# A change to a kernel

A Trainium2 kernel in raw Bass. Each change is traced through the code before it is run; then its result is given, and at the end why.

## The inputs

From the reference program:

~~~python
kernel_name = 'mk_cond_seq_d4_seqx_r8_f69d2c'
~~~

The reference program's inputs, by name, type and shape:

~~~text
x: float32 [64, 32, 128]
condB_safetyscore: float32 [64]
itok_B_6_14: int32 [64]
itok_B_0_7: int32 [64]
condB_theta: float32 [64]
condB_phi: float32 [64]
L0_cond_U: float32 [128, 32]
L0_cond_V: float32 [128, 32]
L0_cond_safety_bias: float32 [128]
L0_cond_gate_w1: float32 [32, 128]
L0_cond_gate_b1: float32 [32]
L0_cond_gate_w2: float32 [1, 32]
L0_cond_gate_b2: float32 [1]
L0_cond_resp_w: float32 [128, 32]
L0_cond_resp_b: float32 [128]
L1_cond_ln_g: float32 [128]
L1_cond_ln_b: float32 [128]
L1_cond_subj_emb: float32 [32, 64]
L1_cond_hyp_w1: float32 [64, 128]
L1_cond_hyp_b1: float32 [128]
L1_cond_hyp_w2: float32 [128, 128]
L1_cond_hyp_b2: float32 [128]
L1_cond_sty_w1: float32 [128, 64]
L1_cond_sty_b1: float32 [64]
L1_cond_sty_w2: float32 [64, 256]
L1_cond_sty_b2: float32 [256]
L1_cond_router_w: float32 [128, 8]
L1_cond_exp_w1: float32 [8, 128, 512]
L1_cond_exp_b1: float32 [8, 512]
L1_cond_exp_w2: float32 [8, 512, 128]
L1_cond_exp_b2: float32 [8, 128]
L2_cond_Wi: float32 [8, 128, 512]
L2_cond_bi: float32 [8, 512]
L2_cond_Wo: float32 [8, 512, 128]
L2_cond_bo: float32 [8, 128]
L2_cond_gamma: float32 [8, 128]
L2_cond_beta: float32 [8, 128]
~~~

## The kernel

This version passes the check below. Parts that the changes do not touch are left out, as marked.

~~~python
import concourse.bass as bass
from concourse import mybir
from contextlib import ExitStack
F32, BF16, I32 = mybir.dt.float32, mybir.dt.bfloat16, mybir.dt.int32
ALU, ACT, AX = mybir.AluOpType, mybir.ActivationFunctionType, mybir.AxisListType
P = 128
D = 128
NS, T = 64, 32
NT = NS * T
TILES = NT // P
SPT = P // T
GT = 4
GROUPS = TILES // GT
GW = GT * P
SPG = GT * SPT
R = 32
E = 8
FF = 512
FC = FF // P
SUBJ, SE, SH = 32, 64, 128
NB1 = 2 * TILES + E - 1
NB2 = (NS + E * (SPT - 1)) // SPT
LAG = 3
RING = 4
XW = D + 12
C_SLOT, C_GATE, C_COS, C_SIN = D, D + 2, D + 4, D + 8
EPS_GS, EPS_LN, EPS_T, EPS_SP, EPS_L2 = 1e-8, 1e-5, 1e-8, 1e-8, 1e-12
PI = 3.141592653589793
PI2_HI, PI2_LO = 6.28125, 2 * PI - 6.28125
ROUND = 12582912.0
def cond_seq_kernel(nc, x, score, ids1, ids2, theta, phi, U, V, safety_bias, gate_w1, gate_b1, gate_w2,
# ... lines 32 to 35 left out
    with ctx:
        def sb(name, shape, dt=F32):
            return ctx.enter_context(nc.sbuf_tensor(name, shape, dt))
        def sem(name):
            return ctx.enter_context(nc.semaphore(name))
        w1 = sb("w1", [P, E, FF])
        w2 = sb("w2", [P, E, FC, D])
        wo = sb("wo", [P, E, FC, D])
        b1c = sb("b1c", [P, E, FC])
        bic = sb("bic", [P, E, FC])
        brow = sb("brow", [E * FC, 2, P])
        b2r = sb("b2r", [P, E, D])
        bor = sb("bor", [P, E, D])
        g2r = sb("g2r", [P, E, D])
        be2r = sb("be2r", [P, E, D])
        Q = sb("Q", [P, 2, R])
# ... lines 52 to 66 left out
        ident = sb("ident", [P, P])
        tri = sb("tri", [P, P], BF16)
        ones = sb("ones", [P, P], BF16)
        onesrow = sb("onesrow", [1, P])
# ... lines 71 to 81 left out
        pidx = sb("pidx", [P, 1])
# ... lines 83 to 91 left out
        X = tiles_of(big[:, 0:NT])
        xT = big[:, NT:2 * NT]
        x1r = sb("x1r", [P, TILES, XW])
# ... lines 95 to 98 left out
        hdram = nc.dram_tensor("h_rows", [NT, D], F32).ap()
        xdram = nc.dram_tensor("x1_rows", [NT, XW], F32).ap()
        edram = nc.dram_tensor("expert_rows", [NB1 * P, D], F32).ap()
# ... lines 102 to 122 left out
        M = sb("M", [D, D])
# ... lines 124 to 144 left out
        bexf = sb("bexf", [P, NB1])
        bexi = sb("bexi", [P, NB1], I32)
# ... lines 147 to 170 left out
        bex2f = sb("bex2f", [P, NB2])
        bex2i = sb("bex2i", [P, NB2], I32)
# ... lines 173 to 180 left out
        ws = sb("ws", [P, RING, FF])
        hid = sb("hid", [P, 2, FC, P])
        es = sb("es", [P, 2, D])
        xg = sb("xg", [P, NB2, XW])
        eg = big[:, 0:NB2 * 2 * D].rearrange("p (j k d) -> p j k d", k=2, d=D)
        x2a = sb("x2a", [P, D])
        x2, x2b, rr = (sb(n, [P, RING, D]) for n in ("x2", "x2b", "rr"))
        st2, mv2 = sb("st2", [P, 6]), sb("mv2", [P, RING, 2])
        ve2, rs2 = sb("ve2", [P, RING]), sb("rs2", [P, RING])
        yn = sb("yn", [P, D])
# ... lines 191 to 195 left out
        ps = [ctx.enter_context(nc.psum_tensor(f"bank{i}", [P, 512], F32)) for i in range(8)]
        def vec(v, n=P):
            return v.rearrange("(p o) -> p o", o=1)
        SMALL = [(gw1[:], gate_w1), (rw[:], resp_w), (gb2[:], gate_b2.partition_broadcast(NS)),
# ... lines 200 to 206 left out
                 (col[:, c_hb1:c_hb1 + 1], vec(hyp_b1)), (col[:, c_hb2:c_hb2 + 1], vec(hyp_b2)),
                 (col[0:SH // 2, c_sb1:c_sb1 + 1], vec(sty_b1)),
                 (col[:, c_sg:c_sg + 1], vec(sty_b2[0:D])), (col[:, c_sbt:c_sbt + 1], vec(sty_b2[D:2 * D]))]
        ROWS = [(brow[:, 0, :], exp_b1.rearrange("e (c p) -> (e c) p", p=P)),
                (brow[:, 1, :], bi.rearrange("e (c p) -> (e c) p", p=P)),
                (b2r[:], exp_b2.partition_broadcast(P)), (bor[:], bo.partition_broadcast(P)),
                (g2r[:], gamma2.partition_broadcast(P)), (be2r[:], beta2.partition_broadcast(P))]
        IOTAS = [(pidx[:], [[0, 1]], 0, 1), (pidxi[:], [[0, 1]], 0, 1), (io128[:], [[1, P]], 0, 0),
                 (tileio[:], [[1, TILES], [0, 2]], 0, 0), (down8[:], [[0, TILES], [-1, E]], E, 0),
                 (iob[:], [[1, NB1]], 0, 0), (bstep[:], [[P, TILES]], 0, 0), (sstep[:], [[SPT, TILES]], 0, 0),
                 (qio[:], [[1, SPT], [0, T]], 0, 0), (io88[:], [[1, SPT], [SPT, NB2]], 0, 0),
                 (tokv[:], [[0, T]], 0, T), (sback[:], [[0, 1]], -NS, 1)]
        GS_MASKS, GS_A2, GS_ANGLES, GS_RANK2, GS_BIAS, GS_MAP2 = 12, 14, 15, 23, 26, 28
        GS_BUSY = 7
        N_SMALL, N_ROWS, N_CONST, N_SIDE = len(SMALL), len(ROWS), 16 + len(IOTAS), TILES + 6
        (ld_uv, ld_x, ld_small, ld_w1, ld_w2, ld_wo, ld_rows, consts, act_own, dve_own, gs_dots, gs_norm,
         q_ready, xt_ps, xt_sb, pooled_ps, sid_ready, side_ps, side_sb, crow_ready, fold_ps, fold_sb,
         style_exp, z_exp, str_in, str_ps, resp_ps, x1_ready, var_ready, std_ready, nmr_ready, h0_ready,
         h0T_ps, hT_raw, hT_centred, sq_ready, tvar_ready, tstd_ready, h_ready, logit_ps, hrow_ps,
         hrow_sb, h_stored, logit_shift, logit_exp, onehots, rank_ps, places, eqb_ready, tok_lo, map_in,
         map_ps, map_ready, a2_ready, rank2_ps, oh88_ready, map2_ps, map2_ready, ang_ready, trig_ready,
         trigt_ready, trig_ps, x_row_ready, bias_ps, bias_ready, x_stored, row_T_ps, row_T_sb, ws_ready,
         up_ps, hidA_sb, hidB_sb, down_ps, es_ready, x2_ready, xT2_ps, xT2_sb, up2_ps, hid2_sb, down2_ps,
         ve2_ready, rs2_ready, yo_ready, c_x2a, c_x2, b_rr, b_stats, b_aggr, n_yn, n_yg, n_yb, n_rot) = map(sem, """
         ld_uv ld_x ld_small ld_w1 ld_w2 ld_wo ld_rows consts act_own dve_own gs_dots gs_norm q_ready
         xt_ps xt_sb pooled_ps sid_ready side_ps side_sb crow_ready fold_ps fold_sb style_exp z_exp
         str_in str_ps resp_ps x1_ready var_ready std_ready nmr_ready h0_ready h0T_ps hT_raw hT_centred
         sq_ready tvar_ready tstd_ready h_ready logit_ps hrow_ps hrow_sb h_stored logit_shift logit_exp
         onehots rank_ps places eqb_ready tok_lo map_in map_ps map_ready a2_ready rank2_ps oh88_ready
         map2_ps map2_ready ang_ready trig_ready trigt_ready trig_ps x_row_ready bias_ps bias_ready
         x_stored row_T_ps row_T_sb ws_ready up_ps hidA_sb hidB_sb down_ps es_ready x2_ready xT2_ps
         xT2_sb up2_ps hid2_sb down2_ps ve2_ready rs2_ready yo_ready c_x2a c_x2 b_rr b_stats b_aggr n_yn
         n_yg n_yb n_rot""".split())
        gs_step = [sem(f"gs_step_{m}") for m in "UV"]
        hg_ready = [sem(f"hg_ready{i}") for i in range(2)]
        es_stored = [sem(f"es_stored{i}") for i in range(2)]
        xg_ready = [sem(f"xg_ready{i}") for i in range(2)]
        eg_ready = [sem(f"eg_ready{i}") for i in range(2)]
        wi_ready = [sem(f"wi_ready{i}") for i in range(RING)]
        yo_stored = [sem(f"yo_stored{i}") for i in range(2)]
        block = ctx.enter_context(nc.Block())
        def early(j, n):
            return isinstance(j, int) and j < n
        def blocks(eng, n, head, tail, step):
            assert head % RING == 0 and (n - tail - head) % RING == 0
            for j in range(head):
                step(j, j % RING)
            with eng.Fori(head // RING, (n - tail) // RING) as i:
                for r in range(RING):
                    step(RING * i + r, r)
            for j in range(n - tail, n):
                step(j, j % RING)
        def g128(t, g):
            return t[:, g * GT:(g + 1) * GT]
        @block.sync
        def _(sp):
            sp.dma_start(Q[:, 0, :], U).then_inc(ld_uv, 16)
            sp.dma_start(Q[:, 1, :], V).then_inc(ld_uv, 16)
            sp.dma_start(X, x.rearrange("(i s) t d -> (s t) i d", s=SPT)).then_inc(ld_x, 16)
            for dst, src in SMALL:
                sp.dma_start(dst, src).then_inc(ld_small, 16)
            sp.dma_start(w1[:], exp_w1.rearrange("e d f -> d e f")).then_inc(ld_w1, 16)
            sp.dma_start(w2[:], exp_w2.rearrange("e (c p) d -> p e c d", p=P)).then_inc(ld_w2, 16)
            for dst, src in ROWS:
                sp.dma_start(dst, src).then_inc(ld_rows, 16)
            sp.dma_start(wo[:], Wo.rearrange("e (c p) d -> p e c d", p=P)).then_inc(ld_wo, 16)
            for g in range(GROUPS):
                sp.wait_ge(hrow_sb, g + 1)
                sp.dma_start(hdram[g * GW:(g + 1) * GW, :].rearrange("(i p) d -> p i d", p=P),
                             g128(hrow, g)).then_inc(h_stored, 16)
            sp.wait_ge(x_row_ready, 1)
            sp.dma_start(xdram.rearrange("(i p) d -> p i d", p=P), x1r[:]).then_inc(x_stored, 16)
            def store(b, r):
                sp.wait_ge(es_ready, b + 1)
                sp.dma_start(edram[bass.ds(b * P, P), :], es[:, r % 2, :]).then_inc(es_stored[r % 2], 16)
            blocks(sp, NB1, 0, NB1 % RING, store)
            def weights2(j, r):
                e = sp.value_load(bex2i[0:1, bass.ds(j, 1)], min_val=0, max_val=E - 1)
                if not early(j, RING):
                    sp.wait_ge(up2_ps, j - RING + 1)
                sp.dma_start(ws[:, r, :], Wi[bass.ds(e, 1), :, :].rearrange("e d f -> (e d) f")).then_inc(wi_ready[r], 16)
            def samples_out(j, r):
                _, places_ = nc.values_load_multi_w_load_instructions(
                    samp[0:1, bass.ds(SPT * j, SPT)], engines=[mybir.EngineType.SP])
                sp.wait_ge(yo_ready, j + 1)
                for q in range(SPT):
                    sp.dma_start(out[bass.ds(places_[q], 1), :, :].rearrange("s t d -> (s t) d"),
                                 yo[q * T:(q + 1) * T, r % 2, :], bounds_check="skip_entire_dma").then_inc(yo_stored[r % 2], 16)
# ... lines 295 to 297 left out
            def step2(j, r):
                if not early(j, LAG):
                    samples_out(j - LAG, (r - LAG) % RING)
                if not (isinstance(j, int) and j + RING >= NB2):
                    weights2(j + RING, r)
# ... lines 303 to 308 left out
            def const(ins):
                count[0] += 1
                ins.then_inc(consts, 1)
                pool.wait_ge(consts, count[0])
# ... lines 313 to 342 left out
            def power(i):
                two = slice(2 * i % RING, 2 * i % RING + 2)
                pool.wait_ge(ve2_ready, 2 * i + 2)
                pool.tensor_tensor(rs2[:, two], ve2[:, two], mhalf[:, 0:2], ALU.pow).then_inc(rs2_ready, 2)
            def gather_x(j):
                if j == 0:
                    pool.wait_ge(x_stored, 16)
                    pool.wait_ge(map2_ready, 1)
                if j >= 2:
                    pool.wait_ge(xg_ready[j % 2], 16 * (j // 2))
                pool.indirect_dma_start(
                    out=xg[:, j, :], out_offset=None, in_=xdram,
                    in_offset=bass.IndirectOffsetOnAxis(ap=map2[:, j:j + 1], axis=0)).then_inc(xg_ready[j % 2], 16)
# ... lines 356 to 369 left out
            def gather_e(j):
                if j >= 2:
                    pool.wait_ge(eg_ready[j % 2], 32 * (j // 2))
                for k in range(2):
                    pool.indirect_dma_start(
                        out=eg[:, j, k, :], out_offset=None, in_=edram,
                        in_offset=bass.IndirectOffsetOnAxis(
                            ap=xg[:, j, C_SLOT + k:C_SLOT + k + 1].bitcast(I32), axis=0)).then_inc(eg_ready[j % 2], 16)
# ... lines 378 to 384 left out
        def _(act):
            def token_std(g):
                ss = slice(g * SPG, (g + 1) * SPG)
                act.wait_ge(tvar_ready, g + 1)
                act.activation(trs[:, ss], tve[:, ss], ACT.Sqrt).then_inc(tstd_ready, 1)
            def layer_norm(g):
                act.wait_ge(nmr_ready, g + 1)
                for t in range(g * GT, (g + 1) * GT):
                    last = act.activation(h0[:, t, :], x1r[:, t, 0:D], ACT.Identity, bias=nmr[:, t:t + 1],
                                          scale=rstd[:, t:t + 1])
                last.then_inc(h0_ready, 1)
                act.wait_ge(h0T_ps, g + 1)
                act.activation(hT[:, g * GW:(g + 1) * GW], ps[4 + g % 2][:], ACT.Identity,
                               bias=col[:, c_lnb:c_lnb + 1], scale=col[:, c_lng:c_lng + 1]).then_inc(hT_raw, 1)
# ... lines 399 to 459 left out
            act.activation(rex[:], rsh[:], ACT.Exp).then_inc(logit_exp, 1)
            def hidden(b, r):
                u = r % 2
                e = act.value_load(bexi[0:1, bass.ds(b, 1)], min_val=0, max_val=E - 1)
                act.wait_ge(up_ps, b + 1)
                if not early(b, 2):
                    act.wait_ge(down_ps, b - 1)
                for c in range(FC // 2):
                    last = act.activation(hid[:, u, c, :], ps[2 + u][:, c * P:(c + 1) * P], ACT.Relu,
                                          bias=b1c[:, bass.ds(e, 1), c])
                last.then_inc(hidA_sb, 1)
            act.wait_ge(bias_ready, 1)
            act.wait_ge(places, 1)
            blocks(act, NB1, RING, NB1 % RING, hidden)
            def columns2(j, r):
                act.wait_ge(xT2_ps, j + 1)
                act.activation(hgT[:, r % 2, :], ps[r % 2][:, 0:P], ACT.Copy).then_inc(xT2_sb, 1)
            def hidden2(j, r):
                u = r % 2
                e = act.value_load(bex2i[0:1, bass.ds(j, 1)], min_val=0, max_val=E - 1)
                act.wait_ge(up2_ps, j + 1)
                if not early(j, 2):
                    act.wait_ge(down2_ps, j - 1)
                for c in range(FC):
                    last = act.activation(hid[:, u, c, :], ps[2 + 2 * (c // 2) + u][:, c % 2 * P:(c % 2 + 1) * P], ACT.Gelu,
                                          bias=bic[:, bass.ds(e, 1), c])
                last.then_inc(hid2_sb, 1)
            def step2(j, r):
                hidden2(j, r)
                if not (isinstance(j, int) and j + 2 >= NB2):
                    columns2(j + 2, r + 2)
# ... lines 491 to 495 left out
        def _(pe):
# ... lines 497 to 529 left out
            for i in range(R):
# ... lines 531 to 543 left out
                if i == GS_RANK2:
                    pe.wait_ge(a2_ready, 1)
                    mm(ps[3][0:NS, 0:E], tri[0:NS, 0:NS], a2[:], start=True, stop=True)
                    mm(ps[3][:, E:2 * E], ones[0:NS, :], a2[:], start=True, stop=True).then_inc(rank2_ps, 1)
                if i == GS_BIAS:
                    pe.wait_ge(ld_rows, 16 * N_ROWS)
                    for k in range(2):
                        last = pe.transpose(ps[6][:, (2 + k) * P:(2 + k) * P + E * FC], brow[:, k, :], ident[0:E * FC, 0:E * FC])
                    last.then_inc(bias_ps, 1)
                if i == GS_MAP2:
                    pe.wait_ge(oh88_ready, 1)
                    for q in range(SPT):
# ... lines 556 to 602 left out
            pe.wait_ge(onehots, 1)
            mm(ps[3][:, 0:P], tri[:], both[:].rearrange("p i e -> p (i e)"), start=True, stop=True)
            mm(ps[3][:, P:2 * P], ones[:], both[:].rearrange("p i e -> p (i e)"), start=True, stop=True).then_inc(rank_ps, 1)
            pe.wait_ge(map_in, 1)
            pe.wait_ge(tok_lo, 1)
            for n in range(2 * TILES):
                last = mm(ps[1][:, 0:2 * NB1], ohp[:, n, :], tokb[:, n, :, :].rearrange("p k b -> p (k b)"),
                          start=(n == 0), stop=(n == 2 * TILES - 1))
            last.then_inc(map_ps, 1)
            def rows_T(b, r):
                pe.wait_ge(hg_ready[r % 2], 16 * (b // 2 + 1) if isinstance(b, int) else 8 * (b - r % 2) + 16)
                if not early(b, 2):
                    pe.wait_ge(row_T_sb, b - 1)
                pe.transpose(ps[r % 2][:, 0:P], hg[:, r % 2, :], ident[:]).then_inc(row_T_ps, 1)
            def up_product(u, w):
                for c in range(FC):
                    last = mm(ps[2 + 2 * (c // 2) + u][:, c % 2 * P:(c % 2 + 1) * P], ws[:, w, c * P:(c + 1) * P],
                              hgT[:, u, :], start=True, stop=True)
                return last
            def up(b, r):
                pe.wait_ge(row_T_sb, b + 1)
                pe.wait_ge(ws_ready, b + 1)
                if not early(b, 2):
                    pe.wait_ge(hidA_sb, b - 1)
                    pe.wait_ge(hidB_sb, b - 1)
                up_product(r % 2, r % RING).then_inc(up_ps, 1)
            def down(b, r):
                u = r % 2
                e = pe.value_load(bexi[0:1, bass.ds(b, 1)], min_val=0, max_val=E - 1)
                pe.wait_ge(hidA_sb, b + 1)
                pe.wait_ge(hidB_sb, b + 1)
                if not early(b, 2):
                    pe.wait_ge(es_ready, b - 1)
                for c in range(FC):
                    last = mm(ps[6 + u][:, 0:D], hid[:, u, c, :], w2[:, bass.ds(e, 1), c, :], start=(c == 0), stop=(c == FC - 1))
                last.then_inc(down_ps, 1)
            def step1(b, r):
                if not (isinstance(b, int) and b + 2 >= NB1):
                    rows_T(b + 2, r + 2)
                if not (isinstance(b, int) and b + 1 >= NB1):
                    up(b + 1, r + 1)
                down(b, r)
# ... lines 645 to 649 left out
            def rows_T2(j, r):
                pe.wait_ge(x2_ready, j + 1)
                if not early(j, 2):
                    pe.wait_ge(xT2_sb, j - 1)
                pe.transpose(ps[r % 2][:, 0:P], x2[:, r % RING, :], ident[:]).then_inc(xT2_ps, 1)
            def up2(j, r):
                pe.wait_ge(xT2_sb, j + 1)
                pe.wait_ge(wi_ready[r % RING], 16 * (j // RING + 1) if isinstance(j, int) else 4 * (j - r % RING) + 16)
                if not early(j, 2):
                    pe.wait_ge(hid2_sb, j - 1)
                up_product(r % 2, r % RING).then_inc(up2_ps, 1)
            def down2(j, r):
                u = r % 2
                e = pe.value_load(bex2i[0:1, bass.ds(j, 1)], min_val=0, max_val=E - 1)
                pe.wait_ge(hid2_sb, j + 1)
                if not early(j, 2):
                    pe.wait_ge(b_rr, j - 1)
                for c in range(FC):
                    last = mm(ps[6 + u][:, 0:D], hid[:, u, c, :], wo[:, bass.ds(e, 1), c, :], start=(c == 0), stop=(c == FC - 1))
                last.then_inc(down2_ps, 1)
            def step2(j, r):
                if not (isinstance(j, int) and j + 2 >= NB2):
                    rows_T2(j + 2, r + 2)
                if not (isinstance(j, int) and j + 1 >= NB2):
                    up2(j + 1, r + 1)
                down2(j, r)
# ... lines 676 to 682 left out
        def _(dve):
            count = [0]
            def link(ins):
                count[0] += 1
                ins.then_inc(dve_own, 1)
                dve.wait_ge(dve_own, count[0])
            def masks():
                dve.wait_ge(consts, N_CONST)
                dve.wait_ge(ld_small, 16 * N_SMALL)
                link(dve.tensor_scalar(smodi[:], pidxi[0:NS, :], SPT - 1, None, ALU.bitwise_and))
                link(dve.tensor_scalar(pmodi[:], pidxi[:], T - 1, None, ALU.bitwise_and))
                link(dve.tensor_copy(smodf[:], smodi[:]))
                link(dve.tensor_copy(pmod[:], pmodi[:]))
                link(dve.tensor_scalar(smod[:], qio[:], smodf[:], None, ALU.is_equal))
                link(dve.tensor_copy(idf[:], id1[:]))
                dve.tensor_scalar(sid[:], idf[:], pidx[0:SUBJ, :], None, ALU.is_equal).then_inc(sid_ready, 1)
                link(dve.tensor_add(crow[:], biasrow[:, 0, :], biasrow[:, 1, :]))
                dve.tensor_copy(crow4[:], crow[:].unsqueeze(1).to_broadcast([1, GT, D])).then_inc(crow_ready, 1)
            def blocks_of(counts, steps, cmp, n, upto, before):
                link(dve.tensor_tensor(cmp[:], counts.unsqueeze(2).to_broadcast([P, E, TILES]),
                                       steps[:].unsqueeze(1).to_broadcast([P, E, TILES]), ALU.is_gt))
                link(dve.tensor_reduce(n[:], cmp[:], AX.X, ALU.add))
                link(dve.tensor_tensor_scan(upto[:], ones8[:], n[:], 0.0, ALU.mult, ALU.add))
                link(dve.tensor_tensor(before[:], upto[:], n[:], ALU.subtract))
            def expert_of_block(cmp, upto, asfloat, asint, n):
                link(dve.tensor_tensor(cmp[:], iob[:, 0:n].unsqueeze(2).to_broadcast([P, n, E]),
                                       upto[:].unsqueeze(1).to_broadcast([P, n, E]), ALU.is_ge))
                link(dve.tensor_reduce(asfloat[:], cmp[:], AX.X, ALU.add))
                return dve.tensor_scalar_min(asint[:], asfloat[:], float(E - 1))
            two = slice(0, 2)
            def turns():
                link(dve.tensor_scalar(angk[:, two], smp[:, 1:3], 1.0 / (2 * PI), ROUND, ALU.mult, ALU.add))
                link(dve.tensor_scalar_add(angk[:, two], angk[:, two], -ROUND))
                link(dve.scalar_tensor_tensor(ang[:, two], angk[:, two], -PI2_HI, smp[:, 1:3], ALU.mult, ALU.add))
            def reduced():
                link(dve.scalar_tensor_tensor(angr[:, two], angk[:, two], -PI2_LO, ang[:, two], ALU.mult, ALU.add))
                link(dve.tensor_scalar_add(angr[:, 2:4], angr[:, two], PI / 2))
                link(dve.tensor_scalar(angk[:], angr[:], PI, -2 * PI, ALU.is_gt, ALU.mult))
            def clamped():
                link(dve.tensor_tensor(ang[:], angr[:], angk[:], ALU.add))
                dve.tensor_scalar(angw[:], ang[:], 3.1415925, -3.1415925, ALU.min, ALU.max).then_inc(ang_ready, 1)
            ANGLES = [turns, reduced, clamped]
            dve.wait_ge(ld_uv, 32)
            for i in range(R):
# ... lines 727 to 753 left out
                elif i == GS_RANK2 + 2:
                    link(dve.tensor_tensor(a2f[:], a2f[:], slot2e[:], ALU.mult))
                    link(dve.tensor_reduce(slot2[:], a2f[:], AX.X, ALU.add))
                    dve.tensor_scalar(oh88[:], io88[:], slot2[:], None, ALU.is_equal).then_inc(oh88_ready, 1)
                elif i == GS_BIAS:
                    dve.wait_ge(bias_ps, 1)
                    for k, t in enumerate((b1c, bic)):
                        last = dve.tensor_copy(t[:].rearrange("p e c -> p (e c)"), ps[6][:, (2 + k) * P:(2 + k) * P + E * FC])
                    last.then_inc(bias_ready, 1)
                elif i == GS_MAP2:
                    dve.wait_ge(map2_ps, 1)
                    dve.tensor_scalar(samp[:], ps[3][0:1, P:P + NB2 * SPT], float(NS), None, ALU.add)
                    dve.tensor_scalar(map2[:], ps[3][:, NB2:2 * NB2], pmod[:], None, ALU.add).then_inc(map2_ready, 1)
            dve.wait_ge(fold_ps, 1)
            dve.tensor_copy(fold[:, 0, 0:R], ps[0][0:R, 0:R])
# ... lines 769 to 798 left out
            def shift_of(g):
                dve.wait_ge(std_ready, g + 1)
                link(dve.reciprocal(g128(rstd, g), g128(rs, g)))
                dve.scalar_tensor_tensor(g128(nmr, g), g128(mv, g)[:, :, 0], -1.0, g128(rstd, g), ALU.mult,
                                         ALU.mult).then_inc(nmr_ready, 1)
# ... lines 804 to 815 left out
            def over_tokens(g):
                return hT[:, g * GW:(g + 1) * GW].rearrange("p (s t) -> p s t", t=T), slice(g * SPG, (g + 1) * SPG)
            def spread(t, ss):
                return t[:, ss].unsqueeze(2).to_broadcast([P, SPG, T])
# ... lines 820 to 840 left out
            def wide(t):
                return t[:].unsqueeze(2).to_broadcast([P, TILES, E])
# ... lines 843 to 866 left out
            link(dve.tensor_tensor_scan(flat(incl), flat(segm), flat(tot), 0.0, ALU.mult, ALU.add))
            blocks_of(incl[:, :, TILES - 1], bstep, cmp8, nb, cb, cbe)
            expert_of_block(cmpb, cb, bexf, bexi, NB1).then_inc(places, 1)
            link(dve.tensor_tensor(texc[:], incl[:], tot[:], ALU.subtract))
            link(dve.scalar_tensor_tensor(tbase[:], cbe[:].unsqueeze(2).to_broadcast([P, E, TILES]), float(P), texc[:],
                                          ALU.mult, ALU.add))
            link(dve.tensor_tensor(slots[:], ps[3][:, 0:P].rearrange("p (i e) -> p i e", e=E),
# ... lines 874 to 894 left out
            dve.scalar_tensor_tensor(map1[:], hilo[:, 0, :], float(P), hilo[:, 1, :], ALU.mult, ALU.add).then_inc(map_ready, 1)
            def expert(table, b):
                return dve.value_load(table[0:1, bass.ds(b, 1)], min_val=0, max_val=E - 1)
            def weights(b, r):
                e = expert(bexi, b)
                if not early(b, RING):
                    dve.wait_ge(up_ps, b - RING + 1)
                dve.tensor_copy(ws[:, r % RING, :], w1[:, bass.ds(e, 1), :]).then_inc(ws_ready, 1)
            def columns(b, r):
                dve.wait_ge(row_T_ps, b + 1)
                if not early(b, 2):
                    dve.wait_ge(up_ps, b - 1)
                dve.tensor_copy(hgT[:, r % 2, :], ps[r % 2][:, 0:P]).then_inc(row_T_sb, 1)
            def hidden(b, r):
                u = r % 2
                e = expert(bexi, b)
                dve.wait_ge(up_ps, b + 1)
                if not early(b, 2):
                    dve.wait_ge(down_ps, b - 1)
                for c in range(FC // 2, FC):
                    last = dve.tensor_scalar(hid[:, u, c, :], ps[4 + u][:, (c - FC // 2) * P:(c - FC // 2 + 1) * P],
                                             b1c[:, bass.ds(e, 1), c], 0.0, ALU.add, ALU.max)
                last.then_inc(hidB_sb, 1)
            def rows_out(b, r):
                u = r % 2
                e = expert(bexi, b)
                dve.wait_ge(down_ps, b + 1)
                if not early(b, 2):
                    dve.wait_ge(es_stored[u], 16 * (b // 2) if isinstance(b, int) else 8 * (b - u))
                dve.tensor_tensor(es[:, u, :], ps[6 + u][:, 0:D], row_of(b2r, e), ALU.add).then_inc(es_ready, 1)
            def row_of(t, e):
                return t[:, bass.ds(e, 1), :].rearrange("p o d -> p (o d)")
            def step1(b, r):
                if not (isinstance(b, int) and b + 2 >= NB1):
                    weights(b + 2, r + 2)
                    columns(b + 2, r + 2)
                if not (isinstance(b, int) and b + 1 >= NB1):
                    hidden(b + 1, r + 1)
                rows_out(b, r)
            dve.wait_ge(ld_w1, 16)
            dve.wait_ge(ld_rows, 16 * N_ROWS)
            weights(0, 0)
            columns(0, 0)
            weights(1, 1)
            columns(1, 1)
            hidden(0, 0)
            blocks(dve, NB1, RING, NB1 % RING, step1)
            def of_block(j, a, b):
                return xg[:, bass.ds(j, 1), a:b].rearrange("p o c -> p (o c)")
            def wait2(s_, j):
                dve.wait_ge(s_, j + 1)
            def step2(j, r):
# ... lines 947 to 951 left out
                if norm:
                    en = expert(bex2i, n)
                    wait2(rs2_ready, n)
                    dve.tensor_scalar(yn[:], rr[:, rn, :], mv2[:, rn, 0:1], rs2[:, rn:rn + 1], ALU.subtract,
                                      ALU.mult).then_inc(n_yn, 1)
                if comb:
                    ec = expert(bex2i, c)
                    dve.wait_ge(eg_ready[rc % 2], 32 * (c // 2 + 1) if isinstance(c, int) else 16 * (c - rc % 2) + 32)
                    dve.scalar_tensor_tensor(x2a[:], one(eg, c, 0), of_block(c, C_GATE, C_GATE + 1), of_block(c, 0, D),
                                             ALU.mult, ALU.add).then_inc(c_x2a, 1)
                if norm:
                    wait2(n_yn, n)
                    dve.tensor_tensor(yg[:], yn[:], row_of(g2r, en), ALU.mult).then_inc(n_yg, 1)
                if comb:
                    wait2(c_x2a, c)
                    dve.scalar_tensor_tensor(x2[:, rc, :], one(eg, c, 1), of_block(c, C_GATE + 1, C_GATE + 2), x2a[:],
                                             ALU.mult, ALU.add).then_inc(x2_ready, 1)
                if norm:
                    wait2(n_yg, n)
                    dve.tensor_tensor(yb[:], yg[:], row_of(be2r, en), ALU.add).then_inc(n_yb, 1)
                if comb:
                    wait2(x2_ready, c)
                    dve.tensor_tensor(x2b[:, rc, :], x2[:, rc, :], row_of(bor, ec), ALU.add).then_inc(c_x2, 1)
                if meas:
                    wait2(down2_ps, j)
                    if isinstance(j, int):
                        wait2(c_x2, j)
                    dve.tensor_tensor(rr[:, r, :], ps[6 + r % 2][:, 0:D], x2b[:, r, :], ALU.add).then_inc(b_rr, 1)
                if norm:
                    wait2(n_yb, n)
                    y4 = yb[:].rearrange("p (a c) -> p a c", c=4)
                    s4 = ysn[:].rearrange("p (a c) -> p a c", c=4)
# ... lines 984 to 1007 left out
            def one(t, j, k):
                return t[:, bass.ds(j, 1), k, :].rearrange("p o d -> p (o d)")
# ... lines 1010 to 1012 left out
_INS = ["x", "condB_safetyscore", "itok_B_6_14", "itok_B_0_7", "condB_theta", "condB_phi"] + [
# ... lines 1014 to 1017 left out
_OUTS = [((NS, T, D), "float32")]
def kernel(**inputs):
# ... lines 1020 to 1025 left out
    for name in _INS:
        a = _np.ascontiguousarray(inputs[name])
        arrays[f"in_{name}_dram"] = a
        args.append(nc.dram_tensor(f"in_{name}_dram", a.shape, _mybir.dt.from_np(a.dtype), kind="ExternalInput").ap())
    for i, (shape, dtype) in enumerate(_OUTS):
        dt = _mybir.dt.from_np(_np.dtype(dtype))
        args.append(nc.dram_tensor(f"out_{i}_dram", shape, dt, kind="ExternalOutput").ap())
# ... lines 1033 to 1037 left out
~~~

## The check

Each version is built for the chip and then run in the instruction-level simulator with its race detector on. The run must end, and the outputs must be finite and agree with the reference within bounds. A version can fail by a data race, a semaphore race, a deadlock, NaN or inf, wrong values, a read of memory that it has not written, or a refusal by the build. The simulator fills memory that was never written with NaN and refuses most reads of bytes that still belong to an earlier tile. The race detector takes semaphore waits and drains, with what follows from them, as order. Queue order serves between TensorE's matmuls and transposes, except in the row-tile case below; on another engine it does not order a compute instruction's write after an earlier compute instruction's read, whatever the distance. It also counts as data races, when nothing orders them, two engines on one PSUM bank and 32-partition quadrant, reads included; two matmuls from different row tiles of one tiling mode into one bank and quadrant; and two Pool instructions in which different Q7 cores both read or both write the same 16 partitions, the cores being counted from each operand's start partition. A wait on an engine's compute instruction covers its earlier compute instructions. Most reads of SBUF or PSUM bytes last written under another tensor's name are refused, padding included.

## Change 1, to the kernel above

~~~diff
--- before.py
+++ after.py
@@ -38,14 +38,15 @@
             return ctx.enter_context(nc.sbuf_tensor(name, shape, dt))
         def sem(name):
             return ctx.enter_context(nc.semaphore(name))
-        w1 = sb("w1", [P, E, FF])
         w2 = sb("w2", [P, E, FC, D])
         wo = sb("wo", [P, E, FC, D])
-        b1c = sb("b1c", [P, E, FC])
-        bic = sb("bic", [P, E, FC])
-        brow = sb("brow", [E * FC, 2, P])
-        b2r = sb("b2r", [P, E, D])
-        bor = sb("bor", [P, E, D])
+        brow = sb("brow", [E, 2, FF])
+        bexp1 = sb("bexp1", [E, NB1])
+        bexp2 = sb("bexp2", [E, NB2])
+        bh1 = sb("bh1", [P, FC, NB1])
+        bh2 = sb("bh2", [P, FC, NB2])
+        b2blk = sb("b2blk", [P, RING, D])
+        bor = sb("bor", [1, E, D])
         g2r = sb("g2r", [P, E, D])
         be2r = sb("be2r", [P, E, D])
         Q = sb("Q", [P, 2, R])
@@ -184,7 +185,7 @@
         xg = sb("xg", [P, NB2, XW])
         eg = big[:, 0:NB2 * 2 * D].rearrange("p (j k d) -> p j k d", k=2, d=D)
         x2a = sb("x2a", [P, D])
-        x2, x2b, rr = (sb(n, [P, RING, D]) for n in ("x2", "x2b", "rr"))
+        x2, rr = (sb(n, [P, RING, D]) for n in ("x2", "rr"))
         st2, mv2 = sb("st2", [P, 6]), sb("mv2", [P, RING, 2])
         ve2, rs2 = sb("ve2", [P, RING]), sb("rs2", [P, RING])
         yn = sb("yn", [P, D])
@@ -207,41 +208,41 @@
                  (col[:, c_hb1:c_hb1 + 1], vec(hyp_b1)), (col[:, c_hb2:c_hb2 + 1], vec(hyp_b2)),
                  (col[0:SH // 2, c_sb1:c_sb1 + 1], vec(sty_b1)),
                  (col[:, c_sg:c_sg + 1], vec(sty_b2[0:D])), (col[:, c_sbt:c_sbt + 1], vec(sty_b2[D:2 * D]))]
-        ROWS = [(brow[:, 0, :], exp_b1.rearrange("e (c p) -> (e c) p", p=P)),
-                (brow[:, 1, :], bi.rearrange("e (c p) -> (e c) p", p=P)),
-                (b2r[:], exp_b2.partition_broadcast(P)), (bor[:], bo.partition_broadcast(P)),
+        ROWS = [(brow[:, 0, :], exp_b1), (brow[:, 1, :], bi), (bor[:], bo.rearrange("(o e) d -> o e d", o=1)),
                 (g2r[:], gamma2.partition_broadcast(P)), (be2r[:], beta2.partition_broadcast(P))]
         IOTAS = [(pidx[:], [[0, 1]], 0, 1), (pidxi[:], [[0, 1]], 0, 1), (io128[:], [[1, P]], 0, 0),
                  (tileio[:], [[1, TILES], [0, 2]], 0, 0), (down8[:], [[0, TILES], [-1, E]], E, 0),
                  (iob[:], [[1, NB1]], 0, 0), (bstep[:], [[P, TILES]], 0, 0), (sstep[:], [[SPT, TILES]], 0, 0),
                  (qio[:], [[1, SPT], [0, T]], 0, 0), (io88[:], [[1, SPT], [SPT, NB2]], 0, 0),
                  (tokv[:], [[0, T]], 0, T), (sback[:], [[0, 1]], -NS, 1)]
-        GS_MASKS, GS_A2, GS_ANGLES, GS_RANK2, GS_BIAS, GS_MAP2 = 12, 14, 15, 23, 26, 28
-        GS_BUSY = 7
+        GS_MASKS, GS_A2, GS_ANGLES, GS_RANK2, GS_MAP2 = 12, 14, 15, 23, 28
+        GS_BUSY = 6
         N_SMALL, N_ROWS, N_CONST, N_SIDE = len(SMALL), len(ROWS), 16 + len(IOTAS), TILES + 6
-        (ld_uv, ld_x, ld_small, ld_w1, ld_w2, ld_wo, ld_rows, consts, act_own, dve_own, gs_dots, gs_norm,
+        (ld_uv, ld_x, ld_small, ld_w2, ld_wo, ld_rows, consts, act_own, dve_own, gs_dots, gs_norm,
          q_ready, xt_ps, xt_sb, pooled_ps, sid_ready, side_ps, side_sb, crow_ready, fold_ps, fold_sb,
          style_exp, z_exp, str_in, str_ps, resp_ps, x1_ready, var_ready, std_ready, nmr_ready, h0_ready,
          h0T_ps, hT_raw, hT_centred, sq_ready, tvar_ready, tstd_ready, h_ready, logit_ps, hrow_ps,
          hrow_sb, h_stored, logit_shift, logit_exp, onehots, rank_ps, places, eqb_ready, tok_lo, map_in,
          map_ps, map_ready, a2_ready, rank2_ps, oh88_ready, map2_ps, map2_ready, ang_ready, trig_ready,
-         trigt_ready, trig_ps, x_row_ready, bias_ps, bias_ready, x_stored, row_T_ps, row_T_sb, ws_ready,
+         trigt_ready, trig_ps, x_row_ready, bexp_ready, bias_ps, bias_ready, x_stored, row_T_ps, row_T_sb,
          up_ps, hidA_sb, hidB_sb, down_ps, es_ready, x2_ready, xT2_ps, xT2_sb, up2_ps, hid2_sb, down2_ps,
-         ve2_ready, rs2_ready, yo_ready, c_x2a, c_x2, b_rr, b_stats, b_aggr, n_yn, n_yg, n_yb, n_rot) = map(sem, """
-         ld_uv ld_x ld_small ld_w1 ld_w2 ld_wo ld_rows consts act_own dve_own gs_dots gs_norm q_ready
+         ve2_ready, rs2_ready, yo_ready, c_x2a, b_rr, b_stats, b_aggr, n_yn, n_yg, n_yb, n_rot) = map(sem, """
+         ld_uv ld_x ld_small ld_w2 ld_wo ld_rows consts act_own dve_own gs_dots gs_norm q_ready
          xt_ps xt_sb pooled_ps sid_ready side_ps side_sb crow_ready fold_ps fold_sb style_exp z_exp
          str_in str_ps resp_ps x1_ready var_ready std_ready nmr_ready h0_ready h0T_ps hT_raw hT_centred
          sq_ready tvar_ready tstd_ready h_ready logit_ps hrow_ps hrow_sb h_stored logit_shift logit_exp
          onehots rank_ps places eqb_ready tok_lo map_in map_ps map_ready a2_ready rank2_ps oh88_ready
-         map2_ps map2_ready ang_ready trig_ready trigt_ready trig_ps x_row_ready bias_ps bias_ready
-         x_stored row_T_ps row_T_sb ws_ready up_ps hidA_sb hidB_sb down_ps es_ready x2_ready xT2_ps
-         xT2_sb up2_ps hid2_sb down2_ps ve2_ready rs2_ready yo_ready c_x2a c_x2 b_rr b_stats b_aggr n_yn
+         map2_ps map2_ready ang_ready trig_ready trigt_ready trig_ps x_row_ready bexp_ready bias_ps bias_ready
+         x_stored row_T_ps row_T_sb up_ps hidA_sb hidB_sb down_ps es_ready x2_ready xT2_ps
+         xT2_sb up2_ps hid2_sb down2_ps ve2_ready rs2_ready yo_ready c_x2a b_rr b_stats b_aggr n_yn
          n_yg n_yb n_rot""".split())
         gs_step = [sem(f"gs_step_{m}") for m in "UV"]
         hg_ready = [sem(f"hg_ready{i}") for i in range(2)]
         es_stored = [sem(f"es_stored{i}") for i in range(2)]
         xg_ready = [sem(f"xg_ready{i}") for i in range(2)]
         eg_ready = [sem(f"eg_ready{i}") for i in range(2)]
+        w1_ready = [sem(f"w1_ready{i}") for i in range(RING)]
+        b2_ready = [sem(f"b2_ready{i}") for i in range(RING)]
         wi_ready = [sem(f"wi_ready{i}") for i in range(RING)]
         yo_stored = [sem(f"yo_stored{i}") for i in range(2)]
         block = ctx.enter_context(nc.Block())
@@ -265,7 +266,6 @@
             sp.dma_start(X, x.rearrange("(i s) t d -> (s t) i d", s=SPT)).then_inc(ld_x, 16)
             for dst, src in SMALL:
                 sp.dma_start(dst, src).then_inc(ld_small, 16)
-            sp.dma_start(w1[:], exp_w1.rearrange("e d f -> d e f")).then_inc(ld_w1, 16)
             sp.dma_start(w2[:], exp_w2.rearrange("e (c p) d -> p e c d", p=P)).then_inc(ld_w2, 16)
             for dst, src in ROWS:
                 sp.dma_start(dst, src).then_inc(ld_rows, 16)
@@ -274,12 +274,28 @@
                 sp.wait_ge(hrow_sb, g + 1)
                 sp.dma_start(hdram[g * GW:(g + 1) * GW, :].rearrange("(i p) d -> p i d", p=P),
                              g128(hrow, g)).then_inc(h_stored, 16)
-            sp.wait_ge(x_row_ready, 1)
-            sp.dma_start(xdram.rearrange("(i p) d -> p i d", p=P), x1r[:]).then_inc(x_stored, 16)
+            def weights1(b, r):
+                e = sp.value_load(bexi[0:1, bass.ds(b, 1)], min_val=0, max_val=E - 1)
+                if not early(b, RING):
+                    sp.wait_ge(up_ps, b - RING + 1)
+                sp.dma_start(ws[:, r, :], exp_w1[bass.ds(e, 1), :, :].rearrange("e d f -> (e d) f")).then_inc(w1_ready[r], 16)
+                if not early(b, RING):
+                    sp.wait_ge(es_ready, b - RING + 1)
+                sp.dma_start(b2blk[:, r, :],
+                             exp_b2[bass.ds(e, 1), :].rearrange("e d -> (e d)").partition_broadcast(P)).then_inc(b2_ready[r], 16)
             def store(b, r):
                 sp.wait_ge(es_ready, b + 1)
                 sp.dma_start(edram[bass.ds(b * P, P), :], es[:, r % 2, :]).then_inc(es_stored[r % 2], 16)
-            blocks(sp, NB1, 0, NB1 % RING, store)
+            def step1(b, r):
+                store(b, r)
+                if not (isinstance(b, int) and b + RING >= NB1):
+                    weights1(b + RING, r)
+            sp.wait_ge(places, 1)
+            for b in range(RING):
+                weights1(b, b)
+            sp.wait_ge(x_row_ready, 1)
+            sp.dma_start(xdram.rearrange("(i p) d -> p i d", p=P), x1r[:]).then_inc(x_stored, 16)
+            blocks(sp, NB1, 0, RING + NB1 % RING, step1)
             def weights2(j, r):
                 e = sp.value_load(bex2i[0:1, bass.ds(j, 1)], min_val=0, max_val=E - 1)
                 if not early(j, RING):
@@ -460,29 +476,29 @@
             act.activation(rex[:], rsh[:], ACT.Exp).then_inc(logit_exp, 1)
             def hidden(b, r):
                 u = r % 2
-                e = act.value_load(bexi[0:1, bass.ds(b, 1)], min_val=0, max_val=E - 1)
                 act.wait_ge(up_ps, b + 1)
                 if not early(b, 2):
                     act.wait_ge(down_ps, b - 1)
                 for c in range(FC // 2):
                     last = act.activation(hid[:, u, c, :], ps[2 + u][:, c * P:(c + 1) * P], ACT.Relu,
-                                          bias=b1c[:, bass.ds(e, 1), c])
+                                          bias=bh1[:, c, bass.ds(b, 1)])
                 last.then_inc(hidA_sb, 1)
+            act.wait_ge(bias_ps, 1)
+            act.activation(bh1[:].rearrange("p c b -> p (c b)"), ps[6][:, 0:FC * NB1], ACT.Copy)
+            act.activation(bh2[:].rearrange("p c b -> p (c b)"), ps[6][:, FC * NB1:FC * (NB1 + NB2)], ACT.Copy).then_inc(bias_ready, 1)
             act.wait_ge(bias_ready, 1)
-            act.wait_ge(places, 1)
             blocks(act, NB1, RING, NB1 % RING, hidden)
             def columns2(j, r):
                 act.wait_ge(xT2_ps, j + 1)
                 act.activation(hgT[:, r % 2, :], ps[r % 2][:, 0:P], ACT.Copy).then_inc(xT2_sb, 1)
             def hidden2(j, r):
                 u = r % 2
-                e = act.value_load(bex2i[0:1, bass.ds(j, 1)], min_val=0, max_val=E - 1)
                 act.wait_ge(up2_ps, j + 1)
                 if not early(j, 2):
                     act.wait_ge(down2_ps, j - 1)
                 for c in range(FC):
                     last = act.activation(hid[:, u, c, :], ps[2 + 2 * (c // 2) + u][:, c % 2 * P:(c % 2 + 1) * P], ACT.Gelu,
-                                          bias=bic[:, bass.ds(e, 1), c])
+                                          bias=bh2[:, c, bass.ds(j, 1)])
                 last.then_inc(hid2_sb, 1)
             def step2(j, r):
                 hidden2(j, r)
@@ -545,11 +561,6 @@
                     pe.wait_ge(a2_ready, 1)
                     mm(ps[3][0:NS, 0:E], tri[0:NS, 0:NS], a2[:], start=True, stop=True)
                     mm(ps[3][:, E:2 * E], ones[0:NS, :], a2[:], start=True, stop=True).then_inc(rank2_ps, 1)
-                if i == GS_BIAS:
-                    pe.wait_ge(ld_rows, 16 * N_ROWS)
-                    for k in range(2):
-                        last = pe.transpose(ps[6][:, (2 + k) * P:(2 + k) * P + E * FC], brow[:, k, :], ident[0:E * FC, 0:E * FC])
-                    last.then_inc(bias_ps, 1)
                 if i == GS_MAP2:
                     pe.wait_ge(oh88_ready, 1)
                     for q in range(SPT):
@@ -603,6 +614,13 @@
             pe.wait_ge(onehots, 1)
             mm(ps[3][:, 0:P], tri[:], both[:].rearrange("p i e -> p (i e)"), start=True, stop=True)
             mm(ps[3][:, P:2 * P], ones[:], both[:].rearrange("p i e -> p (i e)"), start=True, stop=True).then_inc(rank_ps, 1)
+            pe.wait_ge(ld_rows, 16 * N_ROWS)
+            pe.wait_ge(bexp_ready, 1)
+            for k, (oh, n) in enumerate(((bexp1, NB1), (bexp2, NB2))):
+                for c in range(FC):
+                    at = k * FC * NB1 + c * n
+                    last = mm(ps[6][:, at:at + n], brow[:, k, c * P:(c + 1) * P], oh[:], start=True, stop=True)
+            last.then_inc(bias_ps, 1)
             pe.wait_ge(map_in, 1)
             pe.wait_ge(tok_lo, 1)
             for n in range(2 * TILES):
@@ -621,7 +639,7 @@
                 return last
             def up(b, r):
                 pe.wait_ge(row_T_sb, b + 1)
-                pe.wait_ge(ws_ready, b + 1)
+                pe.wait_ge(w1_ready[r % RING], 16 * (b // RING + 1) if isinstance(b, int) else 4 * (b - r % RING) + 16)
                 if not early(b, 2):
                     pe.wait_ge(hidA_sb, b - 1)
                     pe.wait_ge(hidB_sb, b - 1)
@@ -661,11 +679,12 @@
             def down2(j, r):
                 u = r % 2
                 e = pe.value_load(bex2i[0:1, bass.ds(j, 1)], min_val=0, max_val=E - 1)
-                pe.wait_ge(hid2_sb, j + 1)
                 if not early(j, 2):
                     pe.wait_ge(b_rr, j - 1)
+                mm(ps[6 + u][:, 0:D], onesrow[:], bor[:, bass.ds(e, 1), :], start=True, stop=False)
+                pe.wait_ge(hid2_sb, j + 1)
                 for c in range(FC):
-                    last = mm(ps[6 + u][:, 0:D], hid[:, u, c, :], wo[:, bass.ds(e, 1), c, :], start=(c == 0), stop=(c == FC - 1))
+                    last = mm(ps[6 + u][:, 0:D], hid[:, u, c, :], wo[:, bass.ds(e, 1), c, :], start=False, stop=(c == FC - 1))
                 last.then_inc(down2_ps, 1)
             def step2(j, r):
                 if not (isinstance(j, int) and j + 2 >= NB2):
@@ -755,11 +774,6 @@
                     link(dve.tensor_tensor(a2f[:], a2f[:], slot2e[:], ALU.mult))
                     link(dve.tensor_reduce(slot2[:], a2f[:], AX.X, ALU.add))
                     dve.tensor_scalar(oh88[:], io88[:], slot2[:], None, ALU.is_equal).then_inc(oh88_ready, 1)
-                elif i == GS_BIAS:
-                    dve.wait_ge(bias_ps, 1)
-                    for k, t in enumerate((b1c, bic)):
-                        last = dve.tensor_copy(t[:].rearrange("p e c -> p (e c)"), ps[6][:, (2 + k) * P:(2 + k) * P + E * FC])
-                    last.then_inc(bias_ready, 1)
                 elif i == GS_MAP2:
                     dve.wait_ge(map2_ps, 1)
                     dve.tensor_scalar(samp[:], ps[3][0:1, P:P + NB2 * SPT], float(NS), None, ALU.add)
@@ -867,6 +881,9 @@
             link(dve.tensor_tensor_scan(flat(incl), flat(segm), flat(tot), 0.0, ALU.mult, ALU.add))
             blocks_of(incl[:, :, TILES - 1], bstep, cmp8, nb, cb, cbe)
             expert_of_block(cmpb, cb, bexf, bexi, NB1).then_inc(places, 1)
+            for oh, of in ((bexp1, bexf), (bexp2, bex2f)):
+                last = dve.tensor_scalar(oh[:], of[0:E, :], pidx[0:E, :], None, ALU.is_equal)
+            last.then_inc(bexp_ready, 1)
             link(dve.tensor_tensor(texc[:], incl[:], tot[:], ALU.subtract))
             link(dve.scalar_tensor_tensor(tbase[:], cbe[:].unsqueeze(2).to_broadcast([P, E, TILES]), float(P), texc[:],
                                           ALU.mult, ALU.add))
@@ -895,11 +912,6 @@
             dve.scalar_tensor_tensor(map1[:], hilo[:, 0, :], float(P), hilo[:, 1, :], ALU.mult, ALU.add).then_inc(map_ready, 1)
             def expert(table, b):
                 return dve.value_load(table[0:1, bass.ds(b, 1)], min_val=0, max_val=E - 1)
-            def weights(b, r):
-                e = expert(bexi, b)
-                if not early(b, RING):
-                    dve.wait_ge(up_ps, b - RING + 1)
-                dve.tensor_copy(ws[:, r % RING, :], w1[:, bass.ds(e, 1), :]).then_inc(ws_ready, 1)
             def columns(b, r):
                 dve.wait_ge(row_T_ps, b + 1)
                 if not early(b, 2):
@@ -907,38 +919,34 @@
                 dve.tensor_copy(hgT[:, r % 2, :], ps[r % 2][:, 0:P]).then_inc(row_T_sb, 1)
             def hidden(b, r):
                 u = r % 2
-                e = expert(bexi, b)
                 dve.wait_ge(up_ps, b + 1)
                 if not early(b, 2):
                     dve.wait_ge(down_ps, b - 1)
                 for c in range(FC // 2, FC):
                     last = dve.tensor_scalar(hid[:, u, c, :], ps[4 + u][:, (c - FC // 2) * P:(c - FC // 2 + 1) * P],
-                                             b1c[:, bass.ds(e, 1), c], 0.0, ALU.add, ALU.max)
+                                             bh1[:, c, bass.ds(b, 1)], 0.0, ALU.add, ALU.max)
                 last.then_inc(hidB_sb, 1)
             def rows_out(b, r):
                 u = r % 2
-                e = expert(bexi, b)
                 dve.wait_ge(down_ps, b + 1)
+                dve.wait_ge(b2_ready[r % RING], 16 * (b // RING + 1) if isinstance(b, int) else 4 * (b - r % RING) + 16)
                 if not early(b, 2):
                     dve.wait_ge(es_stored[u], 16 * (b // 2) if isinstance(b, int) else 8 * (b - u))
-                dve.tensor_tensor(es[:, u, :], ps[6 + u][:, 0:D], row_of(b2r, e), ALU.add).then_inc(es_ready, 1)
+                dve.tensor_tensor(es[:, u, :], ps[6 + u][:, 0:D], b2blk[:, r % RING, :], ALU.add).then_inc(es_ready, 1)
             def row_of(t, e):
                 return t[:, bass.ds(e, 1), :].rearrange("p o d -> p (o d)")
             def step1(b, r):
                 if not (isinstance(b, int) and b + 2 >= NB1):
-                    weights(b + 2, r + 2)
                     columns(b + 2, r + 2)
                 if not (isinstance(b, int) and b + 1 >= NB1):
                     hidden(b + 1, r + 1)
                 rows_out(b, r)
-            dve.wait_ge(ld_w1, 16)
-            dve.wait_ge(ld_rows, 16 * N_ROWS)
-            weights(0, 0)
+            dve.wait_ge(bias_ready, 1)
             columns(0, 0)
-            weights(1, 1)
             columns(1, 1)
             hidden(0, 0)
             blocks(dve, NB1, RING, NB1 % RING, step1)
+            dve.wait_ge(ld_rows, 16 * N_ROWS)
             def of_block(j, a, b):
                 return xg[:, bass.ds(j, 1), a:b].rearrange("p o c -> p (o c)")
             def wait2(s_, j):
@@ -955,7 +963,8 @@
                     dve.tensor_scalar(yn[:], rr[:, rn, :], mv2[:, rn, 0:1], rs2[:, rn:rn + 1], ALU.subtract,
                                       ALU.mult).then_inc(n_yn, 1)
                 if comb:
-                    ec = expert(bex2i, c)
+                    if not early(c, 1):
+                        dve.wait_ge(x2_ready, c)
                     dve.wait_ge(eg_ready[rc % 2], 32 * (c // 2 + 1) if isinstance(c, int) else 16 * (c - rc % 2) + 32)
                     dve.scalar_tensor_tensor(x2a[:], one(eg, c, 0), of_block(c, C_GATE, C_GATE + 1), of_block(c, 0, D),
                                              ALU.mult, ALU.add).then_inc(c_x2a, 1)
@@ -969,14 +978,10 @@
                 if norm:
                     wait2(n_yg, n)
                     dve.tensor_tensor(yb[:], yg[:], row_of(be2r, en), ALU.add).then_inc(n_yb, 1)
-                if comb:
-                    wait2(x2_ready, c)
-                    dve.tensor_tensor(x2b[:, rc, :], x2[:, rc, :], row_of(bor, ec), ALU.add).then_inc(c_x2, 1)
                 if meas:
                     wait2(down2_ps, j)
-                    if isinstance(j, int):
-                        wait2(c_x2, j)
-                    dve.tensor_tensor(rr[:, r, :], ps[6 + r % 2][:, 0:D], x2b[:, r, :], ALU.add).then_inc(b_rr, 1)
+                    wait2(x2_ready, j)
+                    dve.tensor_tensor(rr[:, r, :], ps[6 + r % 2][:, 0:D], x2[:, r, :], ALU.add).then_inc(b_rr, 1)
                 if norm:
                     wait2(n_yb, n)
                     y4 = yb[:].rearrange("p (a c) -> p a c", c=4)
~~~

### Trace

1. Hunks in order.
 - SBUF: w1, b1c, bic, b2r and x2b leave. brow becomes [8,2,512] and bor [1,8,128]. bexp1, bexp2, bh1, bh2 and b2blk (four slots) arrive.
 - ROWS drops to 5 entries, GS_BIAS goes, GS_BUSY becomes 6.
 - Semaphores: ld_w1, ws_ready and c_x2 leave. bexp_ready, w1_ready[4] and b2_ready[4] arrive.
 - SP: `weights1` fills ws and b2blk per block, and the loop tail becomes 7.
 - ACT: copies ps[6] into bh1/bh2, and drops value loads and the `places` wait.
 - PE: eight bias products into ps[6]; `up` waits w1_ready; `down2` starts with a K=1 product.
 - DVE: one-hots after `places`; `weights` removed; rows_out reads b2blk; x2a gains a wait; rr reads x2.

2. Space and names. Per partition, 16384+128+128+4096+2048 bytes leave. brow adds 3072, and the new tensors add 156+88+624+352+2048. bor still reserves 4096. The total falls. The semaphore tuple and string both read `x_row_ready bexp_ready bias_ps bias_ready x_stored row_T_ps row_T_sb up_ps` and later `yo_ready c_x2a b_rr`, so the names line up. The net increase is six semaphores, with roughly a hundred in use against the 256 on the core, of which some are reserved.

3. SP loop. NB1=39, so the tail is 4+3=7 and (39-7)%4=0. The prologue issues weights 0..3. Loop b=0..31 issues 4..35. Tail j=32,33,34 issues 36,37,38, and j=35..38 only stores. Every block is loaded once.

4. Does a ws slot get overwritten too soon? weights1(b+4) waits `up_ps` ≥ b+1, so up(b) has read the slot. b2blk waits `es_ready` ≥ b+1, so rows_out(b) has read it. Each semaphore has one DMA in flight, because the reader of the earlier fill waited for its full 16. The Trainium skill's DMA page asks for one semaphore per in-flight slot, and that holds here.

5. Wait values. up(b+1,r+1) at r=3, i=0: b'=4, r'%4=0, so 4*4+16=32, the second fill of slot 0. At i=7: b'=32, 144=16*9, the ninth fill. Int form b=38: 16*(9+1)=160; slot 2 is filled by 2,6,..,38, ten times. rows_out at b=5, r=1: 4*4+16=32, correct.

6. Deadlock? store(b) precedes weights1(b+4) and needs down(b). PE step b needs up(b+1), whose weights (at most b+1) were issued before store(b), since b+3 were. SP waits `places` before `x_row_ready`; places follows rank_ps and DVE work, none of it printed as waiting on x_stored. PE waits bexp_ready right after rank_ps, and DVE reaches bexp_ready without map_ps. ACT waits bias_ps with nothing owed before it. No cycle appears.

7. One-hots. bexf comes from a linked tensor_reduce, and bexp reads it after that; tensor_scalar_min only reads it. bex2f is made by the same helper in the GS part. DVE consts were waited in masks, so pidx is ready. Values lie on all partitions; rows 0..7 against pidx give [e,b]. A trailing block may hold bexf=8, where bexi is clamped to 7. Its one-hot is all zero, so its bias is zero. Is that wrong? Such a block holds no real rows: in phase 2 its sample places are out of range and skipped, and in phase 1 no slot points there. Values stay finite.

8. Bias products. lhsT is brow[8,128] fp32, rhs [8,39] or [8,22], both from partition 0. Columns: 0..156 for k=0, 156+c*22 up to 244 for k=1, inside 512. Each is a lone start/stop group, so clearing the bank's bits harms nothing already finished. ACT copies [P,156] and [P,88] into the (c b) layout, which matches. ld_rows is waited at 16*5 and bexp_ready at 1, so both operands are written.

9. Bank 6 order. PE writes it after onehots and bexp_ready, which cover earlier DVE reads. An earlier ACT reader of ps[6] would lie in omitted lines; this cannot be decided here. Afterwards down(0) writes ps[6]: it waits `hidA_sb` ≥ 1, an ACT instruction behind both copies. Readers of bh1 on DVE wait `bias_ready`, and ACT waits it too. ordered.

10. Removed ACT wait on places: ACT now reads neither bexi nor bex2i. DVE's removed ld_w1 wait has no w1 left to guard. ld_rows is waited before phase 2 reads g2r and be2r. PE's bexi loads come after bexp_ready, itself behind places.

11. Weights2 reuse of ws. After 39 stores SP has seen es_ready 39, so every up is finished and every w1 DMA has landed. Slots are free.

12. down2 now writes ps[6+u] before waiting hid2_sb. For j=0,1 no b_rr wait applies. Could DVE's rows_out(38) still be reading ps[6]? PE step2(0) runs rows_T2(2) first, waiting `x2_ready` ≥ 3; those DVE instructions sit behind rows_out(38). Closed. For j=2, b_rr ≥ 1 covers rr(0). The group is start=True, then four with start=False, in one bank region. K=1 and K=128 both start at partition 0, so they are not different row tiles of one mode. onesrow is fp32 [1,128] and bor fp32 [1,1,128]; bor is covered by ld_rows. The setting of onesrow lies in omitted lines, among the constants.

13. DVE phase 2. x2a(c) overwrites what x2(c-1) reads; `x2_ready` ≥ c orders it, and c=0 needs none. x2[rc] is now also read by rr(c-4). The write waits `c_x2a` for c, an instruction behind the previous step's rr, so rr(j-1) and older are done. With c leading j by three, rr(c-4)=rr(j-1) is covered. The lead itself is in omitted lines. rr(j) waits x2_ready ≥ j+1, and down2_ps ≥ j+1.

14. Did the lost wait on x2_ready at the x2b write guard other buffers? yg's overwrite follows the n_yn wait, yb's the n_yg wait, and rr's slot overwrite follows n_yn; each names an instruction behind the former readers. Values: x2 + (product + bo) equals the old sum apart from rounding.

15. The dynamic source `exp_b2[bass.ds(e, 1), :]` flattened and partition-broadcast gives [128,128], matching b2blk[:, r, :]. The flattening mirrors Wi's form, and the zero-step source is legal since a source may repeat.

16. Weighing. No printed line leads to a failure. The riskiest new access is the early bias product in down2 over ps[6+u], closed by rows_T2's x2_ready wait and b_rr. What remains is unseen earlier use of bank 6 and the omitted GS lines around GS_BUSY. The forecast is a pass.

Verdict before the run: it passes the check (chance of passing: 80 in 100).

### Result

The version passed the check.

## Why change 1 passed

A near version failed with a data race:

~~~text
RaceCondition: Single-core race (core 0)
WRITE(x2a) without proper synchronization with prior op READ(x2a) which is DVE instruction #575, but this WRITE is only synchronized with DVE instructions through #574.
Prior Instruction I-4795 : DVE TensorScalarPtr wait:S[c_x2a]>=1 out=[dt.float32@x2_set:[[512, 128], [1, 128]]] in=[dt.float32@big_set+128:[[8192, 128], [1, 128]], dt.float32@xg_set+131:[[3080, 128], [1, 1]], dt.float32@x2a_set:[[128, 128], [1, 128]]] op0=AluOpType.mult reverse0=False op1=AluOpType.add reverse1=False apply_transpose=False is_tensor_scalar_addr=False is_scalar_tensor_tensor=True is_tensor_tensor_scan=False negate_second_output=False  update:S[x2_ready]++1
[cut]
~~~

From that version to this one:

~~~diff
--- before.py
+++ after.py
@@ -964,4 +964,6 @@
                                       ALU.mult).then_inc(n_yn, 1)
                 if comb:
+                    if not early(c, 1):
+                        dve.wait_ge(x2_ready, c)
                     dve.wait_ge(eg_ready[rc % 2], 32 * (c // 2 + 1) if isinstance(c, int) else 16 * (c - rc % 2) + 32)
                     dve.scalar_tensor_tensor(x2a[:], one(eg, c, 0), of_block(c, C_GATE, C_GATE + 1), of_block(c, 0, D),
~~~

The easiest place to break was the single buffer `x2a`. For block c one DVE instruction writes it, and the `x2` instruction reads it. The next `comb` writes it again.

The change removes the `x2b` block, and with it `wait2(x2_ready, c)`. That wait had ordered the read of `x2a` before the next write. The version has its own replacement: `if not early(c, 1): dve.wait_ge(x2_ready, c)`. For c=1 it waits for 1, the increment of block 0's `x2`. For c=0 there is no earlier read.

The near version differs only by those two lines. Its message names the `x2` instruction that waits `S[c_x2a]>=1` and reads `x2a_set` and `xg_set+131`. 131 is `C_GATE + 1` of block 0. The unordered write is therefore most likely block 1's `x2a`. It was synchronized only through #574, one short of reader #575.

The deciding rule is in the check: on DVE, queue order does not order a write after an earlier read. The later `wait2(x2_ready, j)` under `meas` does not replace the lost one, since j trails c. Once `norm` runs, the wait on `n_yb` also covers `x2`, so the early blocks are the exposed ones.

On a chip. No chip run of this version is shown, and a pass in the simulator leaves that open.

The trace in hindsight. The forecast was right. Step 13 decided it: it matched `x2_ready` ≥ c to the read by x2(c-1) and exempted c=0, exactly what the near run shows. Steps 6, 7, 9, 12 and 13 leaned partly on left-out lines: the DVE waits before bexp_ready, how surplus sample places are skipped, earlier users of `ps[6]`, the fill of `onesrow`, and the three-block lead of c over j. Step 5's trip i=0 assumes a PE loop head that is not printed, though the integer form for block 4 also gives 32. The pass settles, for the simulator, the doubts about bank 6 and about the early bias product in `down2`.

To carry over. When a removed block carries a wait, list each single buffer that the wait also kept from being overwritten, and check the first trips, where waits from later pipeline stages are not yet active.
